# A change to a kernel

A Trainium2 kernel in raw Bass. Each change is traced through the code before it is run; then its result is given, and at the end why.

## The inputs

The reference program's inputs, by name, type and shape:

~~~text
L0_attn_x: float16 [4, 512, 512]
L0_attn_Wq: float16 [512, 512]
L0_attn_Wk: float16 [512, 128]
L0_attn_Wv: float16 [512, 128]
L0_attn_Wo: float16 [512, 512]
L0_ffn_SU_ug: float32 [512]
L0_ffn_SU_dp: float32 [2048]
L0_ffn_Wscale_ug: float32 [4096]
L0_ffn_Wscale_dp: float32 [512]
L0_ffn_W_up: float32 [2048, 512]
L0_ffn_W_gate: float32 [2048, 512]
L0_ffn_W_down: float32 [512, 2048]
L1_attn_Wq: float32 [384, 512]
L1_attn_Wk: float32 [384, 512]
L1_attn_Wv: float32 [384, 512]
L1_attn_Wo: float32 [512, 384]
L1_attn_Wb: float32 [6, 512]
L1_attn_Wa: float32 [6, 512]
L1_attn_Wg: float32 [384, 512]
L1_attn_conv_q: float32 [384, 4]
L1_attn_conv_k: float32 [384, 4]
L1_attn_conv_v: float32 [384, 4]
L1_attn_o_norm_w: float32 [64]
L1_attn_A_log: float32 [6]
L1_attn_dt_bias: float32 [6]
L1_ffn_up_weight: float32 [2048, 512]
L1_ffn_down_weight: float32 [512, 2048]
L1_ffn_up_scale: float32 [2048]
L1_ffn_down_scale: float32 [512]
L1_ffn_output_scale: float32 [1]
~~~

## The kernel

This version passes the check below. Parts that the changes do not touch are left out, as marked.

~~~python
import concourse.bass as bass
from concourse import mybir
from contextlib import ExitStack
F32 = mybir.dt.float32
F16 = mybir.dt.float16
I32 = mybir.dt.int32
ALU = mybir.AluOpType
ACT = mybir.ActivationFunctionType
AX = mybir.AxisListType
P = 128
B, T, D = 4, 512, 512
KT = D // P
TT = T // P
NT = B * TT
NH, NKV = 32, 8
G = NH // NKV
DH = D // NH
VW = DH + 1
SC = G * TT
INTER = 2048
FT = INTER // P
UG = 2 * FT
NCH = UG // 4
ONE = 1
RAISE = 16.0
def layer0(nc, d, x1_dram):
    ctx = ExitStack()
    with ctx:
        def sb(name, shape, dt):
            return ctx.enter_context(nc.sbuf_tensor(name, shape, dt))
        def sem(name):
            return ctx.enter_context(nc.semaphore(name))
        bank = [ctx.enter_context(nc.psum_tensor(f"bank{i}", [P, 512], F32)) for i in range(8)]
        SA, SB, OB, GB = bank[0:2], bank[2:4], bank[4], bank[5:8]
        ident = sb("ident", [P, P], F16)
        onecol = sb("onecol", [P, 1], F32)
        epscol = sb("epscol", [P, 1], F32)
        had = sb("had", [P, P], F32)
        wq = sb("wq", [P, KT, NKV, P], F16)
        wk = sb("wk", [P, KT, NKV, P], F16)
        wv = sb("wv", [P, KT, NKV * DH], F16)
        wo = sb("wo", [P, KT, D], F16)
        ug_hi = sb("ug_hi", [P, KT, 2 * INTER], F16)
        ug_lo = sb("ug_lo", [P, KT, 2 * INTER], F16)
        dn = sb("dn", [P, FT, D], F32)
# ... lines 46 to 49 left out
        wsd = sb("wsd", [P, D], F32)
# ... lines 51 to 53 left out
        invp = sb("invp", [P, 1 + NCH], F32)
        sun = sb("sun", [P, KT], F32)
        suc = sb("suc", [P, 2, KT], F32)
# ... lines 57 to 63 stand in the diff
        rs = sb("rs", [P, NT], F32)
        h = sb("h", [P, FT, T], F32)
        hflat = h[:, :, :].rearrange("p a b -> p (a b)")
# ... lines 67 to 69 left out
        q16 = sb("q16", [P, T], F16)
        kA = sb("kA", [P, T], F16)
        qB = sb("qB", [P, T], F16)
        kB = sb("kB", [P, T], F16)
        mS = sb("mS", [P, TT, P], F16)
        probs = sb("probs", [P, 4, T], F16)
        vaug = sb("vaug", [P, TT, NKV, VW], F16)
        rl = sb("rl", [P, SC], F32)
        otok = sb("otok", [P, TT, D], F16)
        oT = sb("oT", [P, KT, T], F16)
        tg = sb("tg", [P, T], F32)
        gs = sb("gs", [P, T], F32)
# ... lines 82 to 88 stand in the diff
            "turns", "x_in0", "x_in1", "x_in2", "x_in3", "const_in", "w_in0", "w_in1", "dn_in", "proj_in", "scal_in",
            "stats", "mvr", "sd_ready", "rs_ready", "xn_ready", "xnT_ps", "xnT_ready",
            "amax_ready", "amax_all", "pow_a", "pow_b", "suc_ready", "bf1", "bf2", "ug_ps", "ug_hi_ready", "ug_lo_ready",
            "sc_ready", "dbf", "dn_ps", "dn_ready", "init",
            "q_ps", "k_ps", "q_ready", "k_ready", "sa_ps", "max_done", "mT_ps", "qka_ready",
            "sb_ps", "p_ready", "pv_done", "rl_ready", "o_done", "v_ps", "v_ready",
            "gate_ps", "tanh_ready", "gs_done", "up_ps", "h_ready",
            "oT_ps", "oT_ready", "down_ps", "fd_done", "th_ready", "g2_done", "wo_ps", "y_done", "x1_ready", "x1_out0", "x1_out1", "xres_in0", "xres_in1", "spare_in")}
        def settle(eng):
            eng.sem_inc(S["turns"], 1)
        OWN0 = {
            "pe": ["sa_ps", "sb_ps", "mT_ps"],
# ... lines 101 to 109 left out
        def _(sp):
# ... lines 111 to 114 left out
            sp.dma_start(ident[:, :], d["ident16"]).then_inc(S["const_in"], 16)
            sp.dma_start(had[:, :], d["had"]).then_inc(S["const_in"], 16)
            sp.dma_start(onecol[:, :], d["onecol"]).then_inc(S["const_in"], 16)
# ... lines 118 to 121 left out
            def load_down():
                sp.wait_ge(S["xnT_ps"], NT)
                sp.dma_start(dn[:, :, :], d["down"]).then_inc(S["dn_in"], 16)
# ... lines 125 to 131 left out
            sp.dma_start(wq[:, :, :, :], d["wq"]).then_inc(S["proj_in"], 16)
            sp.dma_start(wk[:, :, :, :], d["wk"]).then_inc(S["proj_in"], 16)
            sp.dma_start(wv[:, :, :], d["wv"]).then_inc(S["proj_in"], 16)
            sp.dma_start(wo[:, :, :], d["wo"]).then_inc(S["proj_in"], 16)
            sp.dma_start(x1_dram[B].rearrange("t p n -> (t p) n"), d["ug"][0].rearrange("p k n -> (p k) n")).then_inc(S["spare_in"], 16)
            with sp.Fori(0, B) as b:
                for tt in range(TT):
# ... lines 139 to 145 left out
                    sp.dma_start(x1_dram[b, tt - 1], x1[:, (tt - 1) % 2, :]).then_inc(S[f"x1_out{(tt - 1) % 2}"], 16)
                sp.wait_ge(S["x1_ready"], b * TT + TT + ONE)
                settle(sp)
                sp.dma_start(x1_dram[b, TT - 1], x1[:, 1, :]).then_inc(S["x1_out1"], 16)
# ... lines 150 to 152 left out
        @block.gpsimd
        def _(pool):
# ... lines 155 to 160 stand in the diff
                                          bass.bass_isa.ReduceOp.max).then_inc(S["amax_all"], 1)
        @block.vector
        def _(v):
# ... lines 164 to 200 left out
            for c in range(NCH):
# ... lines 202 to 223 left out
                v.tensor_scalar(usc[:, 4 * c:4 * c + 4], wsc[:, 4 * c:4 * c + 4], powr[:, c + 1:c + 2],
                                float(D) ** -0.5 / RAISE, ALU.mult, ALU.mult).then_inc(S["sc_ready"], 1)
# ... lines 226 to 250 left out
            v.sem_inc(S["max_done"], 2)
            def row_max(un, i):
                v.wait_ge(S["sa_ps"], un * SC + i + 1 + ONE)
                qt, j = divmod(i, G)
                v.tensor_reduce(mS[:, qt, 32 * j + DH:32 * j + DH + 1], SA[i % 2][:, :], AX.X,
                                ALU.max).then_inc(S["max_done"], 1)
            def k_copy(un):
                v.wait_ge(S["k_ready"], un + 1)
                v.wait_ge(S["sb_ps"], un * SC + ONE)
                v.tensor_copy(kB[:, :], kA[:, :]).then_inc(S["qka_ready"], 1)
            def q_aug(un):
                v.wait_ge(S["mT_ps"], un + 1 + ONE)
                v.tensor_tensor(qB[:, :], q16[:, :], GB[0][:, :].bitcast(F16)[:, 0:T],
                                ALU.subtract).then_inc(S["qka_ready"], 1)
# ... lines 265 to 269 left out
            def up_mul(u, g, t):
                v.wait_ge(S["gs_done"], u * 2 + t + 1 + ONE)
                v.wait_ge(S["up_ps"], u * 2 + t + 1)
                ft = g * 2 + t
                v.scalar_tensor_tensor(h[:, ft, :], GB[2 * t][:, :], hsc[:, ft:ft + 1] if isinstance(ft, int) else hsc[:, bass.ds(ft, 1)],
                                       gs[:, :], ALU.mult, ALU.mult).then_inc(S["h_ready"], 1)
            def normalise(u, g):
                v.wait_ge(S["pv_done"], u * SC + SC + 4)
                v.wait_ge(S["o_done"], u + ONE)
                ob = OB[:, 0:SC * VW].rearrange("p (t j c) -> p t j c", t=TT, j=G)
                v.reciprocal(rl[:, :].rearrange("p (t j c) -> p t j c", t=TT, c=1),
                             ob[:, :, :, DH:VW]).then_inc(S["rl_ready"], 1)
                v.wait_ge(S["rl_ready"], u + 1)
                v.tensor_tensor(otok[:, :, bass.ds(g * (G * DH), G * DH)].rearrange("p t (j c) -> p t j c", j=G),
# ... lines 284 to 299 stand in the diff
                        if i == 0:
                            v.wait_ge(S["mT_ps"], u + 1 + ONE)
                        row_max(u + 1, i)
# ... lines 303 to 306 left out
                    k_copy(u + 1)
                    q_aug(u + 1)
# ... lines 309 to 311 left out
                u = b * NKV + (NKV - 1)
                gate_mul(u, 0)
                up_mul(u, NKV - 1, 0)
# ... lines 315 to 321 stand in the diff
                    v.tensor_tensor(fd[:, tt % 2, :], GB[1 + tt % 2][:, :], wsd[:, :], ALU.mult).then_inc(S["fd_done"], 1)
# ... lines 323 to 340 stand in the diff
                for kt in range(KT):
                    n = b * KT + kt
                    a.wait_ge(S["xnT_ps"], n + 1)
                    a.activation(xnT[:, kt, b * T:(b + 1) * T], bank[4 + n % 4][:, :].bitcast(F16)[:, 0:T],
                                 ACT.Copy).then_inc(S["xnT_ready"], 1)
            for c in range(NCH):
                a.wait_ge(S["suc_ready"], c + 1)
                for kt in range(KT):
                    n = KT * c + kt
                    a.wait_ge(S["ug_ps"], n + 1)
                    a.activation(ug_hi[:, kt, c * 512:(c + 1) * 512], bank[n % 4][:, :], ACT.Copy,
                                 scale=suc[:, c % 2, kt:kt + 1]).then_inc(S["ug_hi_ready"], 1)
            a.wait_ge(S["sc_ready"], 1)
            for n in range(FT):
                q, r = divmod(n, 4)
                ft = 2 * q + r % 2 + (FT // 2) * (r // 2)
                a.wait_ge(S["dn_ps"], n + 1)
                a.activation(dn[:, ft, :], bank[4 + n % 4][:, :], ACT.Copy,
                             scale=sudn[:, ft:ft + 1]).then_inc(S["dn_ready"], 1)
# ... lines 360 to 372 stand in the diff
                a.activation(probs[:, i % 4, :], SB[i % 2][:, :], ACT.Exp,
                             scale=float(DH) ** -0.5).then_inc(S["p_ready"], 1)
            def tanh_gate(u, g, t):
                a.wait_ge(S["gate_ps"], u * 2 + t + 1)
                a.wait_ge(S["gs_done"], u * 2 + t + ONE)
# ... lines 378 to 391 stand in the diff
                            tanh_gate(u, g, 0)
                    tanh_gate(u, g, 1)
                u = b * NKV + (NKV - 1)
                for i in range(SC):
                    exps(u, i)
# ... lines 397 to 409 stand in the diff
            start(pe, "pe")
            pe.wait_ge(S["const_in"], 48)
            for b in range(B):
                pe.wait_ge(S["xn_ready"], (b + 1) * TT)
                for kt in range(KT):
# ... lines 415 to 417 left out
                    bk = bank[4 + n % 4][:, :].bitcast(F16)
                    for tt in range(TT):
                        mm = pe.transpose(bk[:, tt * P:(tt + 1) * P], xn[:, b * TT + tt, kt * P:(kt + 1) * P], ident[:, :])
# ... lines 421 to 429 left out
            for n in range(FT):
                q, r = divmod(n, 4)
                ft = 2 * q + r % 2 + (FT // 2) * (r // 2)
# ... lines 433 to 435 left out
                pe.matmul(bank[4 + n % 4][:, :], had[:, :], dn[:, ft, :], start=True, stop=True).then_inc(S["dn_ps"], 1)
            pe.wait_ge(S["proj_in"], 64)
            pe.wait_ge(S["dn_ready"], FT)
            pe.wait_ge(S["ug_lo_ready"], KT * NCH)
# ... lines 440 to 461 stand in the diff
                qt, j = divmod(i, G)
                pe.wait_ge(S["max_done"], un * SC + i + 1)
                pe.matmul(SA[i % 2][:, :], q16[32 * j:32 * j + 32, qt * P:(qt + 1) * P],
                          kA[32 * j:32 * j + 32, :], start=True, stop=True).then_inc(S["sa_ps"], 1)
            def maxima(un, first):
                pe.wait_ge(S["max_done"], un * SC + SC + 2)
                if first:
                    pe.wait_ge(S["q_ready"], un + 1)
                else:
                    pe.wait_ge(S["h_ready"], un * 2 - 1 + ONE)
                bk = GB[0][:, :].bitcast(F16)
                for qt in range(TT):
                    mm = pe.transpose(bk[:, qt * P:(qt + 1) * P], mS[:, qt, :], ident[:, :])
                mm.then_inc(S["mT_ps"], 1)
            def score_b(u, i):
                kt, j = divmod(i, G)
                pe.wait_ge(S["p_ready"], u * SC + i + 1)
                pe.matmul(SB[i % 2][:, :], kB[32 * j:32 * j + 32, kt * P:(kt + 1) * P],
                          qB[32 * j:32 * j + 32, :], start=True, stop=True).then_inc(S["sb_ps"], 1)
            def weigh(u, g, i):
                kt, j = divmod(i, G)
                pe.wait_ge(S["p_ready"], u * SC + i + 3)
# ... lines 484 to 489 left out
            def ffn_mm(u, b, g, n, last):
# ... lines 491 to 493 left out
                if r == 0:
                    if grp == 0:
                        pe.wait_ge(S["h_ready"], u * 2 + ONE)
                        pe.wait_ge(S["fd_done"], b * TT + ONE)
                    if grp == 1:
                        pe.wait_ge(S["qka_ready"], u * 2 + 2 + ONE)
                        if not last:
                            pe.wait_ge(S["q_ready"], u + 2)
                    if grp == 2:
                        pe.wait_ge(S["gs_done"], u * 2 + ONE)
                        if not last:
                            pe.wait_ge(S["k_ready"], u + 2)
# ... lines 506 to 508 left out
                w = (ug_hi, ug_lo)[part]
                col = (g * 2 + t) * P + (0 if up else INTER)
# ... lines 511 to 537 stand in the diff
                    for i in range(SC):
                        if i == 0:
                            pe.wait_ge(S["q_ready"], u + 2)
                            pe.wait_ge(S["k_ready"], u + 2)
                        score_a(u + 1, i)
# ... lines 543 to 548 left out
                    weigh(u, g, SC - 2)
# ... lines 550 to 557 left out
                for i in range(SC):
# ... lines 559 to 562 left out
                        weigh(u, g, i - 2)
                    ffn_mm(u, b, g, 8 + i, True)
                weigh(u, g, SC - 2)
# ... lines 566 to 571 stand in the diff
                        pe.wait_ge(S["gs_done"], u * 2 + 2 + ONE)
                        pe.wait_ge(S["h_ready"], u * 2 + 2 + ONE)
# ... lines 574 to 579 stand in the diff
                def turn(kt):
                    if kt == 0:
                        pe.wait_ge(S["o_done"], u + 1 + ONE)
                        pe.wait_ge(S["p_ready"], u * SC + SC + 2)
                    if kt >= 2:
                        pe.wait_ge(S["oT_ready"], b * KT + kt - 1 + ONE)
                    bk = SB[kt % 2][:, :].bitcast(F16)
                    for qt in range(TT):
                        mm = pe.transpose(bk[:, qt * P:(qt + 1) * P], otok[:, qt, kt * P:(kt + 1) * P], ident[:, :])
                    mm.then_inc(S["oT_ps"], 1)
# ... lines 590 to 602 stand in the diff
                down(1)
                turn(2)
                turn(3)
                project(0)
                down(2)
                project(1)
# ... lines 609 to 614 stand in the diff
MT = KW // P
NM = 3 * MT
HH = 3
NW1 = 4 * KW + 2 * LH
# ... lines 619 to 629 left out
HT = 2048 // P
# ... lines 631 to 634 left out
    for tt in range(TT):
# ... lines 636 to 639 left out
    for tt in range(TT + 1):
# ... lines 641 to 659 left out
def layer1(nc, d, x1_dram, lt_dram, s_dram, t_dram, out_dram):
# ... lines 661 to 663 left out
    with ctx:
        def sb(name, shape, dt=F32):
            return ctx.enter_context(nc.sbuf_tensor(name, shape, dt))
# ... lines 667 to 673 left out
        ident, upto, after, ones = (cmat[:, i, :] for i in range(4))
# ... lines 675 to 679 left out
        w1 = sb("w1", [P, 2, KT, NW1], F16)
        w1h, w1l = w1[:, 0], w1[:, 1]
        up = sb("up", [P, KT, 2048], F16)
        down = sb("down", [P, HT, D], F16)
        wo1 = sb("wo1", [P, MT, D])
        cw = sb("cw", [P, NM, CONV])
        usn = sb("usn", [P, HT])
        dsc = sb("dsc", [P, D])
        onw = sb("onw", [P, KW])
# ... lines 689 to 695 stand in the diff
        ipw = sb("ipw", [P, 2])
        un = sb("un", [P, 1])
        unh = sb("unh", [P, 1])
        hid = sb("hid", [P, 2, HT, T], F16)
        xT = sb("xT", [P, KT, 2, T], F16)
# ... lines 701 to 704 left out
        pre = sb("pre", [P, 2, CONV - 1 + T])
        ca = sb("ca", [P, T])
# ... lines 707 to 709 left out
        yT = sb("yT", [P, MT, T])
# ... lines 711 to 718 left out
        big = sb("big", [P, 14, LH, P])
        LT = [big[:, i] for i in range(4)]
# ... lines 721 to 728 stand in the diff
        res = sb("res", [P, 2, D])
        fd, th, sqf, ba = ca, ct, yT[:, 0, :], yT[0:2 * LH, 1, :]
# ... lines 731 to 733 left out
        silf = sil[:, :, :].rearrange("p a b -> p (a b)").bitcast(F16)
        xh = silf[:, 0:TT * D].rearrange("p (t n) -> p t n", t=TT)
        xl = silf[:, TT * D:2 * TT * D].rearrange("p (t n) -> p t n", t=TT)
        bigf = big[:, :, :, :].rearrange("p a b c -> p (a b c)")
        xb = bigf[:, 0:TT * D].rearrange("p (t n) -> p t n", t=TT)
        xs = bigf[:, TT * D:2 * TT * D].rearrange("p (t n) -> p t n", t=TT)
# ... lines 740 to 755 left out
        S = {n: sem("l1_" + n) for n in sum(OWN.values(), []) + [
            "const", "w_in0", "w_in1", "wo_in", "up_in", "dn_in", "turns", "m_h", "m_r", "m_a", "m_p", "un_r", "w1h_r", "w1l_r", "up_r", "down_r",
            "pads", "usn_r", "dsc_r", "negA_r", "onw_r"]}
        def settle(eng):
            eng.sem_inc(S["turns"], 1)
        def start(eng, who):
            for n in OWN[who]:
                eng.sem_inc(S[n], ONE + (3 if n in ("v_took", "a_took") else 0))
# ... lines 764 to 925 left out
        def _(v):
# ... lines 927 to 980 left out
            with v.Fori(0, B) as b:
                def take(*key):
                    v.wait_ge(S["v_full"], b * NV + VI[key] + 1 + ONE)
                    return vbank[VI[key] % 3]
# ... lines 985 to 1028 left out
                v.tensor_scalar(ssq[:, :, 0:LH], bk[:, :, 0:LH], 4e-6, float(HD), ALU.add, ALU.mult).then_inc(S["v_took"], 1)
                v.wait_ge(S["v_took"], b * NV + VI["ss",] + 1 + 3 + ONE)
# ... lines 1031 to 1035 left out
                def matrices(tt):
                    for nm, dst in (("KK", LT[tt]), ("KQ", BT[tt])):
                        for hf in range(2):
                            v.wait_ge(S["GTm_r"], (b * TT + tt) * 2 + hf + 1 + ONE)
                            v.tensor_tensor(dst[:, hf:LH:2, :], mats(take(nm, tt, hf)), GT[:, hf:LH:2, :],
                                            ALU.mult).then_inc(S["v_took"], 1)
# ... lines 1042 to 1078 left out
                small(5)
                for tt in range(TT + 1):
# ... lines 1081 to 1086 stand in the diff
                            bk = take("X", tt, lv, hf)
                            for j in range(HH):
# ... lines 1089 to 1091 left out
                            i.then_inc(S["v_took"], 1)
                    def add_to(dst, src, *key):
                        for hf in range(2):
                            v.tensor_tensor(dst[:, hf:LH:2, :], mats(take(*key, hf)), src[:, hf:LH:2, :],
                                            ALU.add).then_inc(S["v_took"], 1)
# ... lines 1097 to 1100 left out
                    if rec:
                        v.tensor_tensor(heads(Kt), heads(take("k", rt)[:, 0:KW]), hb(vec[:, rt, LH:2 * LH], HD), ALU.mult).then_inc(S["v_took"], 1)
                        v.tensor_tensor(heads(Rv), heads(take("v", rt)[:, 0:KW]), hb(rvs[:, rt, :], HD), ALU.mult).then_inc(S["v_took"], 1)
                        def every(t, hf):
                            return heads(t)[:, hf:LH:2, :]
                        for hf in range(2):
                            bk = take("S", rt, hf)[:, 0:KW].rearrange("p (i h c) -> p i h c", i=2, h=HH)
                            v.tensor_tensor(every(t1, hf), bk[:, 0], hb(nbg[:, rt, hf:LH:2], HD), ALU.mult).then_inc(S["kS_r"], 1)
                            v.tensor_tensor(every(o1, hf), bk[:, 1], hb(vec[:, rt, hf:LH:2], HD), ALU.mult).then_inc(S["v_took"], 1)
                        v.wait_ge(S["kS_r"], (w + 1) * 2 + ONE)
                        v.tensor_tensor(V2, t1, Rv, ALU.add).then_inc(S["V2_r"], 1)
                    if inv:
                        add_to(T_, T_, "Y", tt, 4)
                    if rec:
# ... lines 1115 to 1119 left out
                        v.scalar_tensor_tensor(gt, gt, 1.0, take("gate", rt)[:, 0:KW], ALU.add, ALU.mult).then_inc(S["v_took"], 1)
# ... lines 1121 to 1123 left out
                    if rec:
                        v.tensor_tensor(o1, take("O", rt)[:, 0:KW], o1, ALU.add).then_inc(S["v_took"], 1)
                    if inv:
                        corner_of(6)
                    if rec:
                        v.wait_ge(S["ssS_r"], w + 1 + ONE)
                        v.tensor_tensor(S_[:, nxt, :, :], take("SU", rt)[:, 0:MT * HD].rearrange("p (h c) -> p h c", h=MT), ssS[:, :, :],
                                        ALU.add).then_inc(S["v_took"], 1)
                        v.wait_ge(S["osq"], w + 1 + ONE)
                        v.tensor_reduce(os_[:, 0, :], heads(t1), AX.X, ALU.add).then_inc(S["oss_r"], 1)
# ... lines 1134 to 1137 left out
                    if rec:
                        v.wait_ge(S["orn_r"], w + 1 + ONE)
                        v.tensor_tensor(heads(o1), heads(o1), hb(os_[:, 2, :], HD), ALU.mult).then_inc(S["or_r"], 1)
                        v.wait_ge(S["or_r"], w + 1 + ONE)
                        v.wait_ge(S["gw_r"], w + 1 + ONE)
                        v.tensor_tensor(o1, o1, gt, ALU.mult).then_inc(S["y_r"], 1)
                layernorm(b + 1)
                for tt in range(TT):
# ... lines 1146 to 1148 left out
                    v.tensor_tensor(fd[:, :], fbank[tt % 2][:, :], dsc[:, :], ALU.mult).then_inc(S["fd_r"], 1)
                    v.wait_ge(S["th_r"], w + 1 + ONE)
                    v.scalar_tensor_tensor(th[:, :], th[:, :], 1.0, fd[:, :], ALU.add, ALU.mult).then_inc(S["g2_r"], 1)
                    v.wait_ge(S["g2_r"], w + 1 + ONE)
                    v.scalar_tensor_tensor(fd[:, :], take("wo", tt)[:, :], 0.5, th[:, :], ALU.mult, ALU.mult).then_inc(S["v_took"], 1)
                    v.wait_ge(S["v_took"], b * NV + VI["wo", tt] + 1 + 3 + ONE)
# ... lines 1155 to 1161 stand in the diff
            def turn_x(n, kts):
                for kt in kts:
                    a.wait_ge(S["a_full"], n * NA + kt + 1 + ONE)
                    a.activation(xT[:, kt, :, :].rearrange("p a b -> p (a b)"), abank[kt % 3][:, :].bitcast(F16), ACT.Copy).then_inc(S["a_took"], 1)
# ... lines 1166 to 1169 left out
            for kt in range(KT):
                a.activation(w1h[:, kt], wst[:, kt], ACT.Copy, scale=ipw[:, 0:1]).then_inc(S["w1h_r"], 1)
# ... lines 1172 to 1174 left out
            a.activation(down[:, :, :], dnst, ACT.Sign).then_inc(S["down_r"], 1)
# ... lines 1176 to 1178 left out
            with a.Fori(0, B) as b:
                def take(*key):
                    a.wait_ge(S["a_full"], b * NA + AI[key] + 1 + ONE)
                    return abank[AI[key] % 3]
# ... lines 1183 to 1189 left out
                a.activation(ba, take("ba")[0:2 * LH, :], ACT.Copy, scale=un[0:2 * LH, :]).then_inc(S["a_took"], 1)
                def evict_pre(m):
                    n = b * NM + m
                    a.wait_ge(S["conv"], (n - 1) * CONV + ONE if m >= 2 else b * NM * CONV + ONE)
                    a.activation(pre[:, m % 2, CONV - 1:], take("pre", m)[:, :], ACT.Copy, scale=un[:, :]).then_inc(S["a_took"], 1)
# ... lines 1195 to 1201 left out
                def three_mats(dst, fn, *key):
                    a.activation(dst[:, key[-1]:LH:2, :], take(*key)[:, 0:HH * P].rearrange("p (h c) -> p h c", h=HH), fn).then_inc(S["a_took"], 1)
                def decays(tt):
                    for hf in range(2):
                        if tt:
                            a.wait_ge(S["v_took"], b * NV + VI["KQ", tt - 1, hf] + 1 + 3 + ONE)
                        three_mats(GT, ACT.Exp, "DT", tt, hf)
                for m in range(5):
                    tanh_conv(m)
                    evict_pre(m + 2)
                    if m == 1:
                        a.wait_ge(S["v_took"], b * NV + VI["bat",] + 1 + 3 + ONE)
# ... lines 1214 to 1217 left out
                        a.activation(lz, ez, ACT.Ln, bias=onec[:, :]).then_inc(S["lz_r"], 1)
                tanh_conv(5)
                a.activation(vec[:, :, :].rearrange("p a b -> p (a b)"), take("vec")[:, 0:TT * 3 * LH], ACT.Exp).then_inc(S["a_took"], 1)
# ... lines 1221 to 1226 left out
                a.activation(sT[:, :], take("sT")[0:TT * LH, 0:P], ACT.Copy).then_inc(S["a_took"], 1)
# ... lines 1228 to 1235 left out
                def evict_y(rt):
                    a.activation(yT[:, :, rt * P:(rt + 1) * P], take("yT", rt)[:, 0:KW].rearrange("p (m c) -> p m c", m=MT), ACT.Copy).then_inc(S["a_took"], 1)
                for tt in range(TT + 1):
# ... lines 1239 to 1244 left out
                    if rec:
# ... lines 1246 to 1249 left out
                        a.activation(gt, vbank[VI["gate", rt] % 3][:, 0:KW], ACT.Tanh, scale=unh[:, :]).then_inc(S["gate_t"], 1)
# ... lines 1251 to 1253 left out
                    if inv:
                        three_mats(TTm[tt % 2], ACT.Copy, "TT", tt, 4, 0)
                        three_mats(TTm[tt % 2], ACT.Copy, "TT", tt, 4, 1)
                    if rec:
                        a.activation(U, take("U", rt)[:, 0:KW], ACT.Copy).then_inc(S["a_took"], 1)
# ... lines 1259 to 1261 left out
                    if inv:
                        three_mats(TTm[tt % 2], ACT.Copy, "TT", tt, 5, 0)
# ... lines 1264 to 1270 stand in the diff
                    a.wait_ge(S["fd_r"], w + 1 + ONE)
                    a.wait_ge(S["v_took"], b * NV + VI["wo", tt - 1] + 1 + 3 + ONE if tt else b * NV + 3 + ONE)
                    a.activation(th[:, :], fd[:, :], ACT.Tanh, scale=0.5).then_inc(S["th_r"], 1)
                    turn_x(b + 1, TURNS[tt])
        @block.tensor
        def _(pe):
# ... lines 1277 to 1290 left out
            with pe.Fori(0, B) as b:
                def vfill(*key):
                    pe.wait_ge(S["v_took"], b * NV + VI[key] + 1 + ONE)
# ... lines 1294 to 1319 left out
                three(bk[0:2 * LH, :], lambda i, kt: w1[:, i, kt, 4 * KW:NW1], x_half).then_inc(S["a_full"], 1)
# ... lines 1321 to 1367 left out
                for tt in range(TT):
# ... lines 1369 to 1383 left out
                    if tt == 1:
                        bk = afill("sT")
                        pe.wait_ge(S["small_r"], b * 5 + 3 + ONE)
                        pe.transpose(bk[0:TT * LH, 0:P], sn.rearrange("p t h -> p (t h)"), ident).then_inc(S["a_full"], 1)
# ... lines 1388 to 1393 left out
                ht = UP_HEAD + UP_MID
                def turn_y(rt):
# ... lines 1396 to 1402 stand in the diff
                    T_, TT_ = Tm[tt % 2], TTm[tt % 2]
                    rt = tt - 1
                    w = b * TT + rt
                    ups = UP_STEP[tt]
                    def product_X(lv):
                        for hf in range(2):
                            if lv == LEVELS[0]:
                                pe.wait_ge(S["T0_r"], (b * TT + tt) * 4 + hf + 1 + ONE)
                            else:
                                pe.wait_ge(S["v_took"], b * NV + VI["Y", tt, lv - 1, hf] + 1 + 3 + ONE)
                            mats(vfill, ("X", tt, lv, hf), lambda hh: LT[tt][:, hh, :], lambda hh: T_[:, hh, :])
                    def product_Y(lv):
                        for hf in range(2):
# ... lines 1416 to 1419 left out
                            pe.wait_ge(S["v_took"], b * NV + VI["X", tt, lv, hf] + 1 + 3 + ONE)
                            mats(vfill, ("Y", tt, lv, hf), lambda hh: TT_[:, hh, :], lambda hh: E[:, hh, :])
                    def turn_T(lv):
                        for hf in range(2):
                            pe.wait_ge(S["v_took"], b * NV + VI["Y", tt, lv, hf] + 1 + 3 + ONE)
# ... lines 1425 to 1427 left out
                    if rec:
                        for nm, base in (("k", MT), ("v", 2 * MT)):
                            bk = vfill(nm, rt)
                            for m in range(MT):
# ... lines 1432 to 1439 stand in the diff
                        for hf in range(2):
                            bk = vfill("S", rt, hf)
                            for i, base in enumerate((MT, 0)):
                                for j in range(HH):
                                    mm = pe.matmul(bk[:, (i * HH + j) * HD:(i * HH + j + 1) * HD], head(base, hf + 2 * j, rt),
                                                   S_[64 * hf:64 * hf + 64, rt % 2, j, :], start=True, stop=True)
# ... lines 1446 to 1451 stand in the diff
                        three(bk[:, 0:KW], lambda i, kt: xT[:, kt, i, rk], lambda j, kt: w1[:, j, kt, 3 * KW:4 * KW]).then_inc(S["v_full"], 1)
                    if ups:
# ... lines 1454 to 1459 left out
                    if rec:
                        bk = afill("U", rt)
# ... lines 1462 to 1470 left out
                    if rec:
                        bk = vfill("O", rt)
                        pe.wait_ge(S["a_took"], b * NA + AI["U", rt] + 1 + 3 + ONE)
# ... lines 1474 to 1486 left out
                    if inv:
                        for hf in range(2):
                            pe.wait_ge(S["a_took"], b * NA + AI["TT", tt, 5, hf] + 1 + 3 + ONE)
                            pe.wait_ge(S["v_took"], b * NV + VI["X", tt, 6, hf] + 1 + 3 + ONE)
# ... lines 1491 to 1511 left out
                for i in range(NV - VI["wo", TT - 1] - 1):
                    pe.transpose(vfill("spare", i)[0:2, 0:P], hsel[:, :], ident).then_inc(S["v_full"], 1)
def host_layout(i):
# ... lines 1515 to 1523 left out
    wq = a["L0_attn_Wq"].reshape(D, NKV, G, DH)
    wk = a["L0_attn_Wk"].reshape(D, NKV, 1, DH)
# ... lines 1526 to 1568 left out
def kernel(**inputs):
# ... lines 1570 to 1577 left out
    x1 = nc.dram_tensor("x1_scratch", (B + 1, TT, P, D), F32, kind="Internal").ap()
# ... lines 1579 to 1585 left out
~~~

## The check

Each version is built for the chip and then run in the instruction-level simulator with its race detector on. The run must end, and the outputs must be finite and agree with the reference within bounds. A version can fail by a data race, a semaphore race, a deadlock, NaN or inf, wrong values, a read of memory that it has not written, or a refusal by the build. The simulator fills memory that was never written with NaN and refuses most reads of bytes that still belong to an earlier tile. The race detector takes semaphore waits and drains, with what follows from them, as order. Queue order serves between TensorE's matmuls and transposes, except in the row-tile case below; on another engine it does not order a compute instruction's write after an earlier compute instruction's read, whatever the distance. It also counts as data races, when nothing orders them, two engines on one PSUM bank and 32-partition quadrant, reads included; two matmuls from different row tiles of one tiling mode into one bank and quadrant; and two Pool instructions in which different Q7 cores both read or both write the same 16 partitions, the cores being counted from each operand's start partition. A wait on an engine's compute instruction covers its earlier compute instructions. Most reads of SBUF or PSUM bytes last written under another tensor's name are refused, padding included.

## Change 1, to the kernel above

~~~diff
--- before.py
+++ after.py
@@ -57,7 +57,7 @@
         usc = sb("usc", [P, UG], F32)
         gsc = sb("gsc", [P, FT], F32)
         hsc = sb("hsc", [P, FT], F32)
-        xnT = sb("xnT", [P, KT, B * T], F16)
+        xnT = sb("xnT", [P, KT, (B + 1) * T], F16)
         st = sb("st", [P, NT, 6], F32)
         mv = sb("mv", [P, NT, 2], F32)
         sd = sb("sd", [P, NT], F32)
@@ -82,7 +82,7 @@
         fd = sb("fd", [P, 2, D], F32)
         th = sb("th", [P, 2, D], F32)
         xres = sb("xres", [P, 2, D], F16)
-        x1 = sb("x1", [P, 2, D], F32)
+        x1 = th
         dflat = dn[:, :, :].rearrange("p a b -> p (a b)").bitcast(F16).rearrange("p (i t n) -> p i t n", i=2, t=NT)
         x16, xn = dflat[:, 0], dflat[:, 1]
         S = {n: sem(n) for n in (
@@ -155,6 +155,8 @@
             pool.memset(mS[:, :, :], 0.0).then_inc(S["init"], 1)
             pool.memset(vaug[:, :, :, :], 1.0).then_inc(S["init"], 1)
             pool.memset(epscol[:, :], 1e-5).then_inc(S["init"], 1)
+            for kt in range(KT):
+                pool.memset(xnT[:, kt, B * T:], 0.0).then_inc(S["init"], 1)
             for c in range(1 + NCH):
                 pool.wait_ge(S["amax_ready"], c + 1)
                 pool.partition_all_reduce(amaxa[:, c:c + 1], amax[:, c:c + 1], P,
@@ -284,16 +286,14 @@
                                 ob[:, :, :, 0:DH],
                                 rl[:, :].rearrange("p (t j c) -> p t j c", t=TT, c=1).to_broadcast([P, TT, G, DH]),
                                 ALU.mult).then_inc(S["o_done"], 1)
-            v.wait_ge(S["init"], 3)
+            v.wait_ge(S["init"], 3 + KT)
             v.wait_ge(S["dn_ready"], FT)
             v.wait_ge(S["sc_ready"], 2 * NCH + 3)
+            for i in range(SC):
+                row_max(0, i)
+            k_copy(0)
+            q_aug(0)
             with v.Fori(0, B) as b:
-                for i in range(SC):
-                    if i == 0:
-                        v.wait_ge(S["mT_ps"], b * NKV + ONE)
-                    row_max(b * NKV, i)
-                k_copy(b * NKV)
-                q_aug(b * NKV)
                 with v.Fori(0, NKV - 1) as g:
                     u = b * NKV + g
                     for i in range(SC):
@@ -315,7 +315,7 @@
                 gate_mul(u, 1)
                 up_mul(u, NKV - 1, 1)
                 normalise(u, NKV - 1)
-                for tt in range(TT):
+                def ffn_out(tt):
                     n = b * TT + tt
                     v.wait_ge(S["down_ps"], n + 1)
                     v.wait_ge(S["x1_ready"], (n - 1 if tt >= 2 else b * TT) + ONE)
@@ -323,18 +323,32 @@
                     v.wait_ge(S["th_ready"], n + 1)
                     v.scalar_tensor_tensor(th[:, tt % 2, :], th[:, tt % 2, :], 1.0, fd[:, tt % 2, :],
                                            ALU.add, ALU.mult).then_inc(S["g2_done"], 1)
+                def result(tt):
+                    n = b * TT + tt
                     v.wait_ge(S["g2_done"], n + 1)
                     v.wait_ge(S["wo_ps"], n + 1)
-                    v.scalar_tensor_tensor(fd[:, tt % 2, :], SA[tt % 2][:, :], 0.5, th[:, tt % 2, :],
+                    v.scalar_tensor_tensor(fd[:, tt % 2, :], SB[tt % 2][:, :], 0.5, th[:, tt % 2, :],
                                            ALU.mult, ALU.mult).then_inc(S["y_done"], 1)
                     v.wait_ge(S["y_done"], n + 1 + ONE)
                     v.wait_ge(S[f"x1_out{tt % 2}"], (b * 2 + tt // 2) * 16 + ONE)
                     v.wait_ge(S[f"xres_in{tt % 2}"], (b * 2 + tt // 2 + 1) * 16)
                     v.tensor_tensor(x1[:, tt % 2, :], fd[:, tt % 2, :], xres[:, tt % 2, :], ALU.add).then_inc(S["x1_ready"], 1)
+                un = (b + 1) * NKV
+                for tt in range(TT):
+                    for i in range(4 * tt, 4 * tt + 4):
+                        if i == 0:
+                            v.wait_ge(S["mT_ps"], un + ONE)
+                        row_max(un, i)
+                    ffn_out(tt)
+                    if tt:
+                        result(tt - 1)
+                result(TT - 1)
+                k_copy(un)
+                q_aug(un)
         @block.scalar
         def _(a):
             start(a, "act")
-            a.wait_ge(S["init"], 3)
+            a.wait_ge(S["init"], 3 + KT)
             a.wait_ge(S["mvr"], NT)
             a.activation(sd[:, :], mv[:, :, 1], ACT.Sqrt, bias=epscol[:, :]).then_inc(S["sd_ready"], 1)
             for b in range(B):
@@ -360,13 +374,18 @@
             a.sem_inc(S["p_ready"], 2)
             a.wait_ge(S["const_in"], 48)
             a.wait_ge(S["sc_ready"], 2 * NCH + 3)
-            def projections(un):
+            def projections(un, first):
                 a.wait_ge(S["q_ps"], un + 1)
                 a.wait_ge(S["sa_ps"], un * SC + ONE)
                 a.wait_ge(S["qka_ready"], un * 2 + ONE)
                 a.activation(q16[:, :], GB[0][:, :], ACT.Copy).then_inc(S["q_ready"], 1)
                 a.wait_ge(S["k_ps"], un + 1)
-                a.activation(kA[:, :], GB[1][:, :], ACT.Identity, bias=onecol[:, :]).then_inc(S["k_ready"], 1)
+                a.activation(kA[:, :], (SA[0] if first else GB[1])[:, :], ACT.Identity, bias=onecol[:, :]).then_inc(S["k_ready"], 1)
+            def batch_start(b):
+                a.wait_ge(S["v_ps"], b + 1)
+                a.activation(vaug[:, :, :, 0:DH],
+                             OB[:, :].rearrange("p (t g c) -> p t g c", t=TT, g=NKV), ACT.Copy).then_inc(S["v_ready"], 1)
+                projections(b * NKV, True)
             def exps(u, i):
                 a.wait_ge(S["sb_ps"], u * SC + i + 1 + ONE)
                 a.wait_ge(S["pv_done"], u * SC + i + 1)
@@ -378,14 +397,11 @@
                 ft = g * 2 + t
                 a.activation(tg[:, :], GB[2 - t][:, :], ACT.Tanh,
                              scale=gsc[:, ft:ft + 1] if isinstance(ft, int) else gsc[:, bass.ds(ft, 1)]).then_inc(S["tanh_ready"], 1)
+            batch_start(0)
             with a.Fori(0, B) as b:
-                a.wait_ge(S["v_ps"], b + 1)
-                a.activation(vaug[:, :, :, 0:DH],
-                             OB[:, :].rearrange("p (t g c) -> p t g c", t=TT, g=NKV), ACT.Copy).then_inc(S["v_ready"], 1)
-                projections(b * NKV)
                 with a.Fori(0, NKV - 1) as g:
                     u = b * NKV + g
-                    projections(u + 1)
+                    projections(u + 1, False)
                     for i in range(SC):
                         exps(u, i)
                         if i == 1:
@@ -397,13 +413,14 @@
                     if i == 1:
                         tanh_gate(u, NKV - 1, 0)
                 tanh_gate(u, NKV - 1, 1)
+                batch_start(b + 1)
                 for kt in range(KT):
                     a.wait_ge(S["oT_ps"], b * KT + kt + 1)
                     a.activation(oT[:, kt, :], SB[kt % 2][:, :].bitcast(F16)[:, 0:T], ACT.Copy).then_inc(S["oT_ready"], 1)
                 for tt in range(TT):
                     n = b * TT + tt
                     a.wait_ge(S["fd_done"], n + 1 + ONE)
-                    a.wait_ge(S["y_done"], ((n - 1) if tt >= 2 else b * TT) + ONE)
+                    a.wait_ge(S[f"x1_out{tt % 2}"], (b * 2 + tt // 2) * 16 + ONE)
                     a.activation(th[:, tt % 2, :], fd[:, tt % 2, :], ACT.Tanh, scale=0.5).then_inc(S["th_ready"], 1)
         @block.tensor
         def _(pe):
@@ -440,22 +457,23 @@
             pe.sem_inc(S["pv_done"], 4)
             def xnb(b, kt):
                 return xnT[:, kt, bass.ds(b * T, T)]
-            def projections(un, b, g):
-                first = isinstance(g, int)
+            def project_q(un, b, g):
                 pe.wait_ge(S["qka_ready"], un * 2 + ONE)
-                if first:
+                if isinstance(g, int):
                     pe.wait_ge(S["h_ready"], un * 2 + ONE)
                 for kt in range(KT):
-                    mm = pe.matmul(GB[0][:, :], wq[:, kt, g, :] if first else wq[:, kt, bass.ds(g, 1), :], xnb(b, kt),
+                    mm = pe.matmul(GB[0][:, :], wq[:, kt, g, :] if isinstance(g, int) else wq[:, kt, bass.ds(g, 1), :], xnb(b, kt),
                                    start=kt == 0, stop=kt == KT - 1)
                 mm.then_inc(S["q_ps"], 1)
+            def project_k(un, b, g):
+                first = isinstance(g, int)
                 if first:
-                    pe.wait_ge(S["fd_done"], b * TT + ONE)
+                    pe.wait_ge(S["max_done"], un * SC + 2)
                 else:
                     pe.wait_ge(S["gs_done"], (un - 1) * 2 + ONE)
                     pe.wait_ge(S["k_ready"], un)
                 for kt in range(KT):
-                    mm = pe.matmul(GB[1][:, :], wk[:, kt, g, :] if first else wk[:, kt, bass.ds(g, 1), :], xnb(b, kt),
+                    mm = pe.matmul((SA[0] if first else GB[1])[:, :], wk[:, kt, g, :] if first else wk[:, kt, bass.ds(g, 1), :], xnb(b, kt),
                                    start=kt == 0, stop=kt == KT - 1)
                 mm.then_inc(S["k_ps"], 1)
             def score_a(un, i):
@@ -511,27 +529,31 @@
                 mm = pe.matmul(bk[:, :], w[:, kt, bass.ds(col, P)], xnb(b, kt), start=r == 0, stop=r == 7)
                 if r == 7:
                     mm.then_inc(S["up_ps" if up else "gate_ps"], 1)
-            with pe.Fori(0, B) as b:
+            def batch_start(b):
                 pe.wait_ge(S["o_done"], b * NKV + ONE)
                 for tt in range(TT):
                     for kt in range(KT):
                         mm = pe.matmul(OB[:, tt * P:(tt + 1) * P], xnT[:, kt, bass.ds(b * T + tt * P, P)],
                                        wv[:, kt, :], start=kt == 0, stop=kt == KT - 1)
                 mm.then_inc(S["v_ps"], 1)
-                u0 = b * NKV
-                projections(u0, b, 0)
-                pe.wait_ge(S["q_ready"], u0 + 1)
-                pe.wait_ge(S["k_ready"], u0 + 1)
+                project_q(b * NKV, b, 0)
+                project_k(b * NKV, b, 0)
+            def await_first(un):
+                pe.wait_ge(S["q_ready"], un + 1)
+                pe.wait_ge(S["k_ready"], un + 1)
+            batch_start(0)
+            await_first(0)
+            for i in range(SC):
+                score_a(0, i)
+            maxima(0, True)
+            with pe.Fori(0, B) as b:
+                pe.wait_ge(S["v_ready"], b + 1)
                 pe.wait_ge(S["y_done"], b * TT + ONE)
-                for i in range(SC):
-                    score_a(u0, i)
-                maxima(u0, True)
-                pe.wait_ge(S["v_ready"], b + 1)
-                pe.wait_ge(S["oT_ready"], b * KT + ONE)
                 settle(pe)
                 with pe.Fori(0, NKV - 1) as g:
                     u = b * NKV + g
-                    projections(u + 1, b, g + 1)
+                    project_q(u + 1, b, g + 1)
+                    project_k(u + 1, b, g + 1)
                     for n in range(8):
                         ffn_mm(u, b, g, n, False)
                     pe.wait_ge(S["qka_ready"], u * 2 + 2 + ONE)
@@ -566,6 +588,7 @@
                 weigh(u, g, SC - 1)
                 for n in range(24, 32):
                     ffn_mm(u, b, g, n, True)
+                un = (b + 1) * NKV
                 def down(tt):
                     bk = GB[1 + tt % 2]
                     if tt == 0:
@@ -574,6 +597,10 @@
                     if tt >= 2:
                         pe.wait_ge(S["fd_done"], b * TT + tt - 1 + ONE)
                     for ft in range(FT):
+                        if ft % 4 == 3:
+                            if tt == 0 and ft == 3:
+                                await_first(un)
+                            score_a(un, 4 * tt + ft // 4)
                         mm = pe.matmul(bk[:, :], h[:, ft, tt * P:(tt + 1) * P], dn[:, ft, :],
                                        start=ft == 0, stop=ft == FT - 1)
                     mm.then_inc(S["down_ps"], 1)
@@ -590,13 +617,13 @@
                 def project(tt):
                     if tt == 0:
                         pe.wait_ge(S["oT_ready"], b * KT + KT + ONE)
-                        pe.wait_ge(S["max_done"], u * SC + SC + 2)
                     if tt >= 2:
                         pe.wait_ge(S["y_done"], b * TT + tt - 1 + ONE)
                     for kt in range(KT):
-                        mm = pe.matmul(SA[tt % 2][:, :], oT[:, kt, tt * P:(tt + 1) * P], wo[:, kt, :],
+                        mm = pe.matmul(SB[tt % 2][:, :], oT[:, kt, tt * P:(tt + 1) * P], wo[:, kt, :],
                                        start=kt == 0, stop=kt == KT - 1)
                     mm.then_inc(S["wo_ps"], 1)
+                batch_start(b + 1)
                 down(0)
                 turn(0)
                 turn(1)
@@ -609,6 +636,7 @@
                 down(3)
                 project(2)
                 project(3)
+                maxima(un, True)
 HD = 64
 LH = 6
 KW = LH * HD
@@ -689,7 +717,6 @@
         ab = sb("ab", [P, 2 * LH])
         negA = sb("negA", [P, LH])
         osc = sb("osc", [P, 1])
-        spare = sb("spare", [2, 1])
         am = sb("am", [P, 3])
         ama = sb("ama", [P, 2])
         pw = sb("pw", [P, 2])
@@ -721,8 +748,9 @@
         BT = [big[:, 4 + i] for i in range(4)]
         E, RT, GT, gU = (big[:, i] for i in range(8, 12))
         Tm, TTm = [big[:, 12], GT], [big[:, 13], gU]
-        tok = sb("tok", [P, 7, KW])
-        Rv, Kt, V2, U, o1, t1, gt = (tok[:, i, :] for i in range(7))
+        tok = sb("tok", [P, 8, KW])
+        Rv, Kt, V2, U, t1, gt = (tok[:, i, :] for i in (0, 1, 2, 3, 5, 6))
+        outs = tok[:, 4, :], tok[:, 7, :]
         S_ = sb("S_", [P, 2, MT, HD])
         ssS = sb("ssS", [P, MT, HD])
         os_ = sb("os_", [P, 3, LH])
@@ -1081,6 +1109,7 @@
                     inv, rec = tt < TT, tt > 0
                     T_, TT_ = Tm[tt % 2], TTm[tt % 2]
                     rt = tt - 1
+                    o1 = outs[rt % 2]
                     w = b * TT + rt
                     def corner_of(lv):
                         for hf in range(2):
@@ -1155,7 +1184,7 @@
                     v.wait_ge(S[f"res_in{tt % 2}"], (b * 2 + tt // 2 + 1) * 16 + ONE)
                     v.tensor_tensor(res[:, tt % 2, :], fd[:, :], res[:, tt % 2, :], ALU.add).then_inc(S["out_r"], 1)
                 for i in range(NV - VI["wo", TT - 1] - 1):
-                    v.tensor_copy(spare[:, :], take("spare", i)[0:2, 0:1]).then_inc(S["v_took"], 1)
+                    v.tensor_copy(am[0:2, 0:1], take("spare", i)[0:2, 0:1]).then_inc(S["v_took"], 1)
         @block.scalar
         def _(a):
             start(a, "act")
@@ -1264,7 +1293,7 @@
                         three_mats(TTm[tt % 2], ACT.Copy, "TT", tt, 5, 1)
                     if rec:
                         a.wait_ge(S["v_took"], b * NV + VI["O", rt] + 1 + 3 + ONE)
-                        a.activation(t1, o1, ACT.Square).then_inc(S["osq"], 1)
+                        a.activation(t1, outs[rt % 2], ACT.Square).then_inc(S["osq"], 1)
                 evict_y(TT - 1)
                 for tt in range(TT):
                     w = b * TT + tt
@@ -1396,7 +1425,7 @@
                     bk = afill("yT", rt)
                     pe.wait_ge(S["y_r"], b * TT + rt + 1 + ONE)
                     for m in range(MT):
-                        mm = pe.transpose(bk[:, m * P:(m + 1) * P], o1[:, m * P:(m + 1) * P], ident)
+                        mm = pe.transpose(bk[:, m * P:(m + 1) * P], outs[rt % 2][:, m * P:(m + 1) * P], ident)
                     mm.then_inc(S["a_full"], 1)
                 for tt in range(TT + 1):
                     inv, rec = tt < TT, tt > 0
@@ -1432,8 +1461,6 @@
                                 mm = pe.transpose(bk[:, m * P:(m + 1) * P], sil[:, base + m, rt * P:(rt + 1) * P], ident)
                             mm.then_inc(S["v_full"], 1)
                         if rt:
-                            turn_y(rt - 1)
-                        if rt:
                             pe.wait_ge(S["v_took"], b * NV + VI["SU", rt - 1] + 1 + 3 + ONE)
                         else:
                             pe.wait_ge(S["S0_r"], b + 1 + ONE)
@@ -1446,6 +1473,8 @@
                             mm.then_inc(S["v_full"], 1)
                     if inv:
                         product_Y(4)
+                    if tt > 1:
+                        turn_y(tt - 2)
                     if rec:
                         rk = slice(rt * P, (rt + 1) * P)
                         bk = vfill("gate", rt)
~~~

### Trace

1. The diff in order.
- Layer 0 `xnT` gains one batch of columns. `x1` becomes another name for `th`.
- Pool adds KT memsets of `xnT[:, kt, B * T:]`, each incrementing `init`. Vector and Scalar now wait for `3 + KT`.
- Vector: unit 0's `row_max`, `k_copy` and `q_aug` move ahead of the batch loop. The tail splits into `ffn_out` and `result`, four `row_max(un, i)` calls precede each `ffn_out`, and the output projection is read from `SB`.
- Scalar: `batch_start` takes over the v eviction and first projections, and k comes from `SA[0]`. `batch_start(b + 1)` precedes the oT copies. Tanh waits on `x1_out`.
- Tensor: `project_q`/`project_k` are split, `batch_start(b + 1)` precedes `down(0)`, `score_a` calls sit inside `down`, `project` writes `SB`, and `maxima(un, True)` comes last.
- Layer 1: `spare` is replaced by `am[0:2, 0:1]`, `tok` gets 8 rows, `o1` gets two buffers `outs`, and `turn_y` moves after `product_Y(4)`.

2. Space. `xnT` grows by 4*512*2 = 4096 bytes per partition, and the dropped `x1` frees 2*512*4 = 4096. In layer 1, `tok` grows by 384*4 = 1536 bytes and `spare` goes. The layer 1 total cannot be formed from the printed lines.

3. Who writes the extra `xnT` columns before `xnb(4, kt)` reads 2048..2559? Pool does, and its `init` reaches 3+4 = 7. Scalar waits for 7 before `sd`, and Tensor later waits for `dn_ready` from Scalar, so the zeros are ordered before the read. The phantom unit 32 gets q = 0 and k = bias, both finite.

4. Does `x1 = th` let Scalar overwrite a tile being stored? Tile n's tanh waits for `x1_out{tt%2} >= (b * 2 + tt // 2) * 16 + ONE`. For b=0, tt=2 that is 17, the store of tile 0 in full. That store follows `x1_ready` from `result(0)`, which Vector issues after `ffn_out(1)` and before `ffn_out(2)`. Tile 2's store needs tile 2's tanh, so no later increment can satisfy the wait early.

5. `SA[0]` for k: `project_k` waits for `max_done >= un*SC + 2`. With the initial 2, that means every earlier row maximum has been taken. `await_first` then waits for `k_ready` before the first `score_a`, so Scalar's read is finished before the bank is overwritten.

6. `SB` for the projection: `project(0)` waits for all four `oT_ready`, `project(2)` waits for `y_done` of tile 0, and the next batch waits for `y_done >= b*TT + ONE`. The last wait also covers the `fd` reads of `GB[1]`, because Vector's `result(3)` follows every `ffn_out`.

7. Do the `score_a` calls inside `down` find their maxima in time? Tensor's order is `batch_start(b+1), down(0), turn(0), turn(1), down(1), turn(2), turn(3), project(0), down(2), ...`. `down(0)` issues scores 0..3 at ft = 3, 7, 11, 15, and `down(1)` issues 4..7.
`score_a` says `pe.wait_ge(S["max_done"], un * SC + i + 1)`. Vector adds 2 once at the start and 1 per row maximum. The wait in `maxima` for `un*SC + SC + 2` agrees with that count, leaving no extra offset.
For b=0, un=8 and the base is 128. Score 0 wants 129 and the semaphore already holds 130. Score 3 wants 132, that is, rows 0 and 1. Score 5 wants 134, rows 0..3. Score 6 wants 135, so five maxima, rows 0..4.

8. When does Vector do row 4? At tt=0 its loop does rows 0..3 and then calls `ffn_out(0)`. Row 4 belongs to tt=1 and follows `ffn_out(0)`. After row 3 `max_done` is 134. `ffn_out(0)` waits for `down_ps >= 1`, which `down(0)` supplies, and increments `fd_done`. It then reaches `v.wait_ge(S["th_ready"], n + 1)`, here 1, before the `g2_done` instruction.

9. Who raises `th_ready`? Only Scalar's tanh loop. On Scalar the printed order is `batch_start(b + 1)`, then `for kt in range(KT)` with `a.wait_ge(S["oT_ps"], b * KT + kt + 1)` and the oT copy, then the tanh loop. The first tanh therefore comes after the waits for `oT_ps` = 1, 2, 3, 4. Values 1 and 2 come from `turn(0)` and `turn(1)`. Values 3 and 4 come from `turn(2)` and `turn(3)`, which Tensor issues after `down(1)`.

10. Can the circle open elsewhere? Tensor at ft=11 of `down(1)` waits for `max_done` 135. Vector at 134 waits for `th_ready` 1. Scalar waits for `oT_ps` 3, with Tensor's `turn(2)` behind the blocked score. The Trainium skill (PSUM) says matmuls start and complete in program order on Tensor and that the Scalar and Vector queues are strict FIFO. Its permitted reordering on Tensor pulls weight loads ahead, not a later transpose past a waiting matmul. The two `SA` banks give only two scores of lead, already counted by the initial 2. No other engine increments these semaphores in the printed lines. The circle is closed for b=0, whatever the timing.

11. Do the steps before it complete, so that this point is reached? Unit 7's `normalise` gives `o_done` 8 plus offset, `batch_start(1)` runs, and Scalar evicts v, q and k. `await_first(8)` passes, `down(0)` completes with rows 0..3, and both first turns run. Nothing there waits on later work.

12. Layer 1, briefly. `outs[rt % 2]` is written after the S fill, which follows `turn_y(rt - 2)` on Tensor. The moved `turn_y` still precedes `vfill("gate", rt)`, so its `y_r` wait still orders `gt` reuse. No `afill` lies between the old and new positions, so the fill order holds. The hidden reads of `am` cannot be checked here.

13. Weighing: the memory accesses traced in layer 0 are ordered. The circle of steps 7 to 10 is certain in the first batch's tail, before layer 1 begins. The forecast is a hang with Tensor on `max_done`, Vector on `th_ready` and Scalar on `oT_ps`.

Verdict before the run: it deadlocks (chance of passing: 3 in 100).

### Result

The version deadlocked.

~~~text
DeadlockException: Deadlock detected!
simulate(): machine quiescent with 25 timeline(s) still parked — deadlock:
  Core 0: DVE waits for ACT, ACT waits for PE, PE waits for DVE.
  The program has branches, so an instruction said to be still to come may never run.
  Core 0: DVE is stuck at I-810 (TensorScalarPtr, kernel.py:324): th_ready (Sem157) is 0 and must be >= 1. ACT I-1383 (Activation, kernel.py:424) would add 1, but comes 4 instructions after I-1370, where ACT is stuck; 3 more instructions would add to it.
  Core 0: ACT is stuck at I-1370 (Activation, kernel.py:419): oT_ps (Sem153) is 2 and must be >= 3. PE I-2619 (Matmult, kernel.py:615) adds 1 o
~~~

## Trying a fix

Steps 8 to 10 hold the fault: DVE at `th_ready` 0 of 1 is `ffn_out(0)`, ACT at `oT_ps` 2 of 3 needs `turn(2)`. PE's own entry is cut; step 7 puts it in `down(1)` at score 6. Issuing `turn(2)` and `turn(3)` before `down(1)` must break the circle.

~~~diff
--- before.py
+++ after.py
@@ -628,7 +628,7 @@
                 turn(0)
                 turn(1)
-                down(1)
                 turn(2)
                 turn(3)
+                down(1)
                 project(0)
                 down(2)
~~~

All four turns need only `oT_ready` from copies already fed, so the first tanh releases row 4 before `down(1)` needs it. Score 10 needs row 8, behind `result(0)`, fed by `project(0)` before `down(2)`; score 14 needs row 12, behind `result(1)`, fed by `project(1)` before `down(3)`. The `SB` waits stay valid and no count or space changes. Left-out SP lines and the layer 1 changes, not reached so far, are the remaining risk. Chance of passing: 84 in 100.

The patched version passed the check.

The patched version passed, so the circle is gone and no second fault showed in the check; it was not run on a chip. The patch cures the fault. It gives up `down(1)` between `turn(1)` and `turn(2)`, whose wait for `oT_ready` no longer has that work before it. The forecast's "All four turns need only `oT_ready`" is false: `turn(0)` waits for `o_done` and `p_ready`, and `turn(1)` has no wait of its own.

## Why change 1 failed

The deciding rule is the code's waits, with the Trainium skill (PSUM) giving strict FIFO on Scalar and Vector and program order of matmuls: an engine held at a wait cannot give what stands behind it. The kernel before the change also had `down(1)` before `turn(2)`, but no `score_a` inside `down`, so Tensor never waited there for Vector's maxima. By that rule a chip would hang too (not run).

The trace in hindsight. Steps 7 to 10 decided it, and they hold. The message also bears out step 11: the tail is reached and both first turns complete. Step 12 left the hidden reads of `am` open, and its claim about `afill` positions passes over left-out lines. The failing run stopped in layer 0 and says nothing of either. The patched version keeps those edits and passed, which settles them for the check only.

To carry over. When waiting work is moved into an engine's existing loop, such as `score_a` inside `down`, count how many increments the partner can give before its own next wait. Then follow that wait through every engine back to what the first engine issues only later.
